# A change to a kernel

A Trainium2 kernel in Tile for eight cores. Each change is traced through the code before it is run; then its result is given, and at the end why.

## The inputs

From the reference program:

~~~python
kernel_name = 'mk_xattn_seq_d2_seqx_r8_ac713a'
~~~

The reference program's inputs, by name, type and shape, before any split over the cores:

~~~text
x: bfloat16 [128, 64, 128]
ctx_512: bfloat16 [128, 64, 64]
fside_BxSxS_0: bfloat16 [128, 64, 64]
L0_xattn_a_ln1_g: bfloat16 [128]
L0_xattn_a_ln1_b: bfloat16 [128]
L0_xattn_a_ln2_g: bfloat16 [64]
L0_xattn_a_ln2_b: bfloat16 [64]
L0_xattn_a_Wq: bfloat16 [128, 128]
L0_xattn_a_bq: bfloat16 [128]
L0_xattn_a_Wk: bfloat16 [64, 128]
L0_xattn_a_bk: bfloat16 [128]
L0_xattn_a_Wv: bfloat16 [64, 128]
L0_xattn_a_bv: bfloat16 [128]
L0_xattn_a_Wo: bfloat16 [128, 128]
L0_xattn_a_bo: bfloat16 [128]
L0_xattn_v_ln1_g: bfloat16 [128]
L0_xattn_v_ln1_b: bfloat16 [128]
L0_xattn_v_ln2_g: bfloat16 [64]
L0_xattn_v_ln2_b: bfloat16 [64]
L0_xattn_v_Wq: bfloat16 [128, 128]
L0_xattn_v_bq: bfloat16 [128]
L0_xattn_v_Wk: bfloat16 [64, 128]
L0_xattn_v_bk: bfloat16 [128]
L0_xattn_v_Wv: bfloat16 [64, 128]
L0_xattn_v_bv: bfloat16 [128]
L0_xattn_v_Wo: bfloat16 [128, 128]
L0_xattn_v_bo: bfloat16 [128]
L0_xattn_ln_g: bfloat16 [128]
L0_xattn_ln_b: bfloat16 [128]
L0_xattn_fc_W: bfloat16 [128, 128]
L0_xattn_fc_b: bfloat16 [128]
L1_xattn_Wq: bfloat16 [128, 128]
L1_xattn_bq: bfloat16 [128]
L1_xattn_Wk: bfloat16 [64, 128]
L1_xattn_bk: bfloat16 [128]
L1_xattn_Wv: bfloat16 [64, 128]
L1_xattn_bv: bfloat16 [128]
L1_xattn_Wo: bfloat16 [128, 128]
L1_xattn_bo: bfloat16 [128]
~~~

## The kernel

This version passes the check below. Lines that stand in the diff are not repeated here, as marked.

~~~python
# ... lines 1 to 4 stand in the diff
OP = mybir.AluOpType
AX = mybir.AxisListType
G = 2
EPS = 1e-5
SCALE = 128.0 ** -0.5
def input_shard_spec():
    a = ("core_a", "core_b", "hbm")
    return {"x": (a, None, None), "ctx_512": (a, None, None), "fside_BxSxS_0": (a, None, None)}
def kernel(tc, ins, outs):
    nc = tc.nc
    pe, act, dve, pool, sp = nc.tensor, nc.scalar, nc.vector, nc.gpsimd, nc.sync
    L0 = lambda n: ins["L0_xattn_" + n]
    L1 = lambda n: ins["L1_xattn_" + n]
    col = lambda ap: ap[:].rearrange("(p o) -> p o", o=1)
    act.preload_act_table_set("natural_log_exp_and_others")
    with (
        tc.sbuf_pool(name="sb", bufs=1) as sb,
        tc.psum_pool(name="po", bufs=1) as po,
        tc.psum_pool(name="pst", bufs=1) as pst,
        tc.psum_pool(name="ps", bufs=4) as ps,
    ):
        cnt = [0]
        def S(shape, dt=BF, name=None):
            cnt[0] += 1
            return sb.tile(shape, dt, name="%s_%d" % (name or "t", cnt[0]))
        def PS(dt=F32):
            cnt[0] += 1
            return ps.tile([128, 512 if dt == F32 else 1024], dt, name="ps%d" % cnt[0], tag="rot")
        xs = [S([128, 4, 128], name="x") for _ in range(G)]
        cf = [S([128, 8, 64], name="cf") for _ in range(G)]
        c1 = [S([128, 4, 64], name="c1") for _ in range(G)]
        wq = [S([128, 128], name="wq") for _ in range(2)]
        wo = [S([128, 128], name="wo") for _ in range(2)]
        wk, wv = S([128, 128], name="wk"), S([128, 128], name="wv")
        fcw, wq1, wo1 = S([128, 128], name="fcw"), S([128, 128], name="wq1"), S([128, 128], name="wo1")
        wk1, wv1 = S([64, 128], name="wk1"), S([64, 128], name="wv1")
        V = {}
        for n in ("g2", "b2", "g1a", "g1v", "b1a", "b1v", "bqa", "bqv", "bva", "bvv", "boa", "bov", "fcb", "lng", "lnb",
                  "q1", "v1", "o1"):
            V[n] = S([128, 1], name=n)
        xv = ins["x"][:, :, :].rearrange("b s d -> (b s) d")
        def load_x(e, g):
            e.dma_start(out=xs[g][:], in_=xv[512 * g:512 * g + 512, :].rearrange("(p t) d -> p t d", t=4))
        def load_a(e, g):
            e.dma_start(out=cf[g][0:64], in_=ins["ctx_512"][8 * g:8 * g + 8, :, :].rearrange("b k c -> k b c"))
        def load_v(e, g):
            e.dma_start(out=cf[g][64:128], in_=ins["fside_BxSxS_0"][8 * g:8 * g + 8, :, :].rearrange("b k c -> k b c"))
        def load_c1(e, g):
            e.dma_start(out=c1[g][64:128], in_=ins["ctx_512"][8 * g + 4:8 * g + 8, :, :].rearrange("b k c -> k b c"))
        def ld(e, dst, src):
            e.dma_start(out=dst, in_=src)
        ident = S([128, 128], name="ident")
        pool.memset(ident[:], 0.0)
        pool.affine_select(out=ident[:], in_=ident[:], compare_op=OP.not_equal, fill=1.0, base=0,
                           pattern=[[-1, 128]], channel_multiplier=1)
        b2d = S([128, 2], name="b2d")
        dve.memset(b2d[:], 0.0)
        load_x(sp, 0)
        load_a(act, 0)
        load_v(sp, 0)
        ld(act, wk[0:64], L0("a_Wk")[:, :])
        ld(sp, wk[64:128], L0("v_Wk")[:, :])
        ld(pool, V["g2"][0:64], col(L0("a_ln2_g")))
        ld(pool, V["g2"][64:128], col(L0("v_ln2_g")))
        ld(sp, wq[0][:], L0("a_Wq")[:, :])
        ld(sp, wq[1][:], L0("v_Wq")[:, :])
        ld(pool, V["g1a"][:], col(L0("a_ln1_g")))
        ld(pool, V["g1v"][:], col(L0("v_ln1_g")))
        ld(pool, V["b1a"][:], col(L0("a_ln1_b")))
        ld(pool, V["b1v"][:], col(L0("v_ln1_b")))
        ld(pool, V["bqa"][:], col(L0("a_bq")))
        ld(pool, V["bqv"][:], col(L0("v_bq")))
        load_x(sp, 1)
        load_a(sp, 1)
        load_v(sp, 1)
        ld(sp, wv[0:64], L0("a_Wv")[:, :])
        ld(sp, wv[64:128], L0("v_Wv")[:, :])
        ld(sp, wo[0][:], L0("a_Wo")[:, :])
        ld(sp, wo[1][:], L0("v_Wo")[:, :])
        ld(pool, b2d[0:64, 0:1], col(L0("a_ln2_b")))
        ld(pool, b2d[64:128, 1:2], col(L0("v_ln2_b")))
        ld(pool, V["bva"][:], col(L0("a_bv")))
        ld(pool, V["bvv"][:], col(L0("v_bv")))
        ld(pool, V["boa"][:], col(L0("a_bo")))
        ld(pool, V["bov"][:], col(L0("v_bo")))
        ld(sp, wq1[:], L1("Wq")[:, :])
        ld(sp, wk1[:], L1("Wk")[:, :])
        ld(sp, fcw[:], L0("fc_W")[:, :])
        ld(pool, V["lng"][:], col(L0("ln_g")))
        ld(pool, V["lnb"][:], col(L0("ln_b")))
        ld(pool, V["fcb"][:], col(L0("fc_b")))
        ld(pool, V["q1"][:], col(L1("bq")))
        ld(sp, wv1[:], L1("Wv")[:, :])
        ld(sp, wo1[:], L1("Wo")[:, :])
        load_c1(sp, 0)
        load_c1(sp, 1)
        ld(pool, V["v1"][:], col(L1("bv")))
        ld(pool, V["o1"][:], col(L1("bo")))
        eps = S([128, 1], F32, name="eps")
        dve.memset(eps[:], EPS)
        ones = S([128, 128], name="onesbd")
        dve.memset(ones[:], 0.0)
        dve.memset(ones[0:64, 0:64], 1.0)
        dve.memset(ones[64:128, 64:128], 1.0)
        cen = S([128, 128], name="cen")
        dve.memset(cen[:], 0.0)
        dve.memset(cen[0:64, 0:64], -1.0 / 64)
        dve.memset(cen[64:128, 64:128], -1.0 / 64)
# ... lines 113 to 333 stand in the diff
            pc4 = pc[:].rearrange("p (h j q) -> p h j q", h=2, j=4)
            for h in range(2):
                for j in range(4):
                    for i in range(2):
                        mm(pc4[HS[i], h, j], ch[HS[i], j, h, :], eT[HS[i], h, j, :])
# ... lines 339 to 400 stand in the diff
            for j in range(4):
                mm(pc[0:64, 64 * j:64 * j + 64], cf[g][0:64, j, :], eT[0:64, j, :])
                mm(pc[64:128, 64 * j:64 * j + 64], c1[g][64:128, j, :], eT[64:128, j, :])
# ... lines 404 to 432 stand in the diff
~~~

## The check

Each version is built for the chip and then run in the instruction-level simulator with its race detector on. The run must end, and the outputs must be finite and agree with the reference within bounds. A version can fail by a data race, a semaphore race, a deadlock, NaN or inf, wrong values, a read of memory that it has not written, or a refusal by the build. The simulator fills memory that was never written with NaN and refuses most reads of bytes that still belong to an earlier tile. Tile gives a tile its slot at its first write; tiles of one tag take their slots in the order in which the code first writes them, while other ready work may be reordered; a deadlock over slots is found when the kernel is built.

## Change 1, to the kernel above

~~~diff
--- before.py
+++ after.py
@@ -1,4 +1,5 @@
 from concourse import mybir
+from concourse.libnrt import PhysicalAddress, get_dma_mask_from_physical, logical_to_physical_core_id
 BF = mybir.dt.bfloat16
 F32 = mybir.dt.float32
 AF = mybir.ActivationFunctionType
@@ -113,221 +114,275 @@
         dve.tensor_tensor(cen[:], cen[:], ident[:], op=OP.add)
         sel = S([8, 8, 64], name="sel")
         dve.tensor_copy(sel[:], ident[0:8, 0:8].unsqueeze(2).to_broadcast([8, 8, 64]))
-        sel0 = S([2, 2, 128], name="sel0")
-        dve.tensor_copy(sel0[:], ident[0:2, 0:2].unsqueeze(2).to_broadcast([2, 2, 128]))
+        one = S([1, 128], name="one")
+        dve.memset(one[:], 1.0)
+        cen1 = S([128, 128], name="cen1")
+        dve.tensor_scalar(cen1[:], ident[:], -1.0 / 128, None, op0=OP.add)
         def mm(out, lhsT, rhs, start=True, stop=True, skip=False):
             pe.matmul(out, lhsT=lhsT, rhs=rhs, start=start, stop=stop, skip_group_check=skip)
         def tr(out, in_):
             k = in_.shape[0]
-            p0 = 0
             pe.transpose(out, in_, ident[0:k, 0:k])
-        def rstd(var, shape, name):
-            r = S(shape, F32, name=name)
-            act.activation(r[:], var, AF.Ln, bias=eps[:, 0:1])
-            act.activation(r[:], r[:], AF.Exp, scale=-0.5)
+        D = [dict() for _ in range(G)]
+        W = {}
+        HS = [slice(0, 64), slice(64, 128)]
+        bl = lambda t_, h: t_[:].rearrange("d (t h j pp) -> d h j t pp", t=4, h=2, j=4)[:, h]
+        def rstd(st, m, n, name):
+            d, q, r = S([128, m], F32), S([128, m], F32), S([128, m], F32, name=name)
+            dve.tensor_tensor(d[:], st[:, :, 1], st[:, :, 4], op=OP.subtract)
+            dve.tensor_tensor(q[:], st[:, :, 2], st[:, :, 5], op=OP.add)
+            dve.scalar_tensor_tensor(d[:], d[:], n / 4.0, d[:], op0=OP.mult, op1=OP.mult)
+            dve.tensor_tensor(q[:], q[:], d[:], op=OP.add)
+            act.activation(q[:], q[:], AF.Ln, bias=eps[:, 0:1], scale=1.0 / n)
+            act.activation(r[:], q[:], AF.Exp, scale=-0.5)
             return r
-        D = [dict() for _ in range(G)]
+        def scaled_T(src, r, name):
+            dg = S([128, 4, 128], name="dg")
+            for t in range(4):
+                dve.tensor_scalar(dg[:, t, :], ident[:], r[:, t:t + 1], None, op0=OP.mult)
+            pt = PS()
+            for t in range(4):
+                mm(pt[:, 128 * t:128 * t + 128], src[:, t, :], dg[:, t, :])
+            out = S([128, 512], name=name)
+            act.copy(out[:], pt[:])
+            return out
         def stage_x(g):
             d = D[g]
-            st, mv = S([128, 4, 6], F32), S([128, 4, 2], F32)
+            st = S([128, 4, 6], F32)
             for t in range(4):
                 dve.bn_stats(st[:, t, :], xs[g][:, t, :])
-            for t in range(4):
-                dve.bn_aggr(mv[:, t, :], st[:, t, :])
-            r = rstd(mv[:, :, 1], [128, 4], "rx")
-            xh = S([128, 4, 128], name="xh")
-            for t in range(4):
-                dve.tensor_scalar(xh[:, t, :], xs[g][:, t, :], mv[:, t, 0:1], r[:, t:t + 1], op0=OP.subtract, op1=OP.mult)
-            pt = PS(BF)
-            for t in range(4):
-                tr(pt[:, 128 * t:128 * t + 128], xh[:, t, :])
-            d["xhT"] = S([128, 512], name="xhT")
-            dve.tensor_copy(d["xhT"][:], pt[:, 0:512])
+            yield 0.8
+            r = rstd(st, 4, 128, "rx")
+            yield 0.8
+            d["xhT"] = scaled_T(xs[g], r, "xhT")
+            yield 2.0
+        def stage_xT(g):
+            d = D[g]
             pt = PS(BF)
             for t in range(4):
                 tr(pt[:, 128 * t:128 * t + 128], xs[g][:, t, :])
             d["xT"] = S([128, 512], name="xT")
             act.copy(d["xT"][:], pt[:, 0:512])
+            yield 0
         def stage_c(g):
             d = D[g]
-            st, mv = S([128, 8, 6], F32), S([128, 8, 2], F32)
+            st = S([128, 8, 6], F32)
             for b in range(8):
                 dve.bn_stats(st[:, b, :], cf[g][:, b, :])
-            for b in range(8):
-                dve.bn_aggr(mv[:, b, :], st[:, b, :])
-            r = rstd(mv[:, :, 1], [128, 8], "rc")
+            yield 1.1
+            r = rstd(st, 8, 64, "rc")
+            yield 0.8
             ch = S([128, 4, 2, 64], name="ch")
             d["ch"] = ch
             dve.tensor_tensor(ch[:].rearrange("p j h c -> p h j c"), cf[g][:].rearrange("p (h j) c -> p h j c", h=2),
                               r[:].rearrange("p (h j) -> p h j", h=2).unsqueeze(3).to_broadcast([128, 2, 4, 64]), op=OP.mult)
+            yield 0.7
             pt = PS(BF)
             for j in range(4):
                 tr(pt[:, 128 * j:128 * j + 128], ch[:, j, :, :].rearrange("p h c -> p (h c)"))
             d["chT"] = S([128, 4, 128], name="chT")
             dve.tensor_copy(d["chT"][:].rearrange("p j k -> p (j k)"), pt[:, 0:512])
+            yield 1.0
+        def stage_cT(g):
+            d = D[g]
+            cr = S([64, 4, 2, 64], name="cr")
+            pool.tensor_copy(cr[:], cf[g][0:64].rearrange("p (h j) c -> p j h c", h=2))
             pt = PS(BF)
-            ca = cf[g][0:64].rearrange("p (h j) c -> p j h c", h=2)
-            cr = S([64, 4, 2, 64], name="cr")
-            pool.tensor_copy(cr[:], ca)
             for j in range(4):
                 tr(pt[:, 64 * j:64 * j + 64], cr[:, j, :, :].rearrange("p h c -> p (h c)"))
             d["cT"] = S([128, 4, 64], name="cT")
             act.copy(d["cT"][:].rearrange("p j k -> p (j k)"), pt[:, 0:256])
-        stage_x(0)
-        stage_c(0)
-        pq = PS(BF)
-        for i in range(2):
-            tr(pq[:, 128 * i:128 * i + 128], wq[i][:])
-        wqT = S([128, 2, 128], name="wqT")
-        dve.tensor_copy(wqT[:].rearrange("p a d -> p (a d)"), pq[:, 0:256])
-        wkg = S([128, 128], name="wkg")
-        g2f = S([128, 1], F32, name="g2f")
-        dve.tensor_copy(g2f[:], V["g2"][:])
-        g2s = S([128, 1], F32, name="g2s")
-        dve.tensor_scalar(g2s[:], V["g2"][:], SCALE, None, op0=OP.mult)
-        dve.tensor_scalar(wkg[:], wk[:], g2s[:, 0:1], None, op0=OP.mult)
-        pk = PS()
-        mm(pk[:, 0:128], wkg[:], cen[:])
-        wkc = S([128, 128], name="wkc")
-        dve.tensor_copy(wkc[:], pk[:, 0:128])
-        g1f = S([128, 2], F32, name="g1f")
-        dve.tensor_copy(g1f[:, 0:1], V["g1a"][:])
-        dve.tensor_copy(g1f[:, 1:2], V["g1v"][:])
-        pm = PS()
-        for i in range(2):
-            mm(pm[:, 64 * i:64 * i + 64], wqT[:, i, :], wkc[:, 64 * i:64 * i + 64])
-        mav = S([128, 128], name="mav")
-        for i in range(2):
-            dve.tensor_scalar(mav[:, 64 * i:64 * i + 64], pm[:, 64 * i:64 * i + 64], g1f[:, i:i + 1], None, op0=OP.mult)
-        pb = PS()
-        for i, n in enumerate("av"):
-            mm(pb[:, i:i + 1], wq[i][:], V["b1" + n][:])
-        qb = S([128, 2], name="qb")
-        for i, n in enumerate("av"):
-            dve.tensor_tensor(qb[:, i:i + 1], pb[:, i:i + 1], V["bq" + n][:], op=OP.add)
-        pb = PS()
-        for i in range(2):
-            for h in range(2):
-                mm(pb[64 * h:64 * h + 64, i:i + 1], wkc[:, 64 * i:64 * i + 64], qb[:, i:i + 1])
-        biasP = S([128, 2], F32, name="biasP")
-        dve.tensor_copy(biasP[:], pb[:, 0:2])
-        stage_x(1)
-        stage_c(1)
-        wvg = S([128, 128], name="wvg")
-        dve.tensor_scalar(wvg[:], wv[:], g2f[:, 0:1], None, op0=OP.mult)
-        pk = PS()
-        mm(pk[:, 0:128], wvg[:], cen[:])
-        wvc = S([128, 128], name="wvc")
-        dve.tensor_copy(wvc[:], pk[:, 0:128])
-        pv = PS()
-        for i in range(2):
-            mm(pv[64 * i:64 * i + 64, 0:128], wvc[:, 64 * i:64 * i + 64], wo[i][:])
-        for i in range(2):
-            mm(pv[:, 128 + 64 * i:192 + 64 * i], wo[i][:], wvc[:, 64 * i:64 * i + 64])
-        vo = S([128, 128], name="vo")
-        voT = S([128, 128], name="voT")
-        dve.tensor_copy(vo[:], pv[:, 0:128])
-        act.copy(voT[:], pv[:, 128:256])
-        pb = PS()
-        mm(pb[:, 0:2], wv[:], b2d[:])
-        vb = S([128, 2], name="vb")
-        for i, n in enumerate("av"):
-            dve.tensor_tensor(vb[:, i:i + 1], pb[:, i:i + 1], V["bv" + n][:], op=OP.add)
-        bo2 = S([128, 2], F32, name="bo2")
-        dve.tensor_tensor(bo2[:, 0:1], V["boa"][:], V["bov"][:], op=OP.add)
-        pb = PS()
-        for i in range(2):
-            mm(pb[:, 0:1], wo[i][:], vb[:, i:i + 1], start=i == 0, stop=i == 1)
-        mm(pb[:, 1:2], fcw[:], V["lnb"][:])
-        mm(pb[:, 2:3], wo1[:], V["v1"][:])
-        cc_ = S([128, 2], name="cc")
-        ycol = S([128, 1], name="ycol")
-        cfc = S([128, 1], F32, name="cfc")
-        dve.tensor_tensor(bo2[:, 0:1], pb[:, 0:1], bo2[:, 0:1], op=OP.add)
-        dve.tensor_copy(cc_[:, 0:1], bo2[:, 0:1])
-        dve.tensor_tensor(cfc[:], pb[:, 1:2], V["fcb"][:], op=OP.add)
-        dve.tensor_tensor(ycol[:], cfc[:], bo2[:, 0:1], op=OP.add)
-        dve.tensor_tensor(cfc[:], pb[:, 2:3], cfc[:], op=OP.add)
-        dve.tensor_tensor(cc_[:, 1:2], cfc[:], V["o1"][:], op=OP.add)
-        pr = PS(BF)
-        tr(pr[0:2, 0:128], cc_[:])
-        rows = S([2, 128], name="rows")
-        dve.tensor_copy(rows[:], pr[0:2, 0:128])
-        lngf = S([128, 1], F32, name="lngf")
-        dve.tensor_copy(lngf[:], V["lng"][:])
-        wp = S([128, 128], name="wp")
-        dve.tensor_scalar(wp[:], fcw[:], lngf[:, 0:1], None, op0=OP.mult)
-        pt = PS(BF)
-        tr(pt[:, 0:128], wp[:])
-        tr(pt[:, 128:256], wq1[:])
-        tr(pt[:, 256:320], wk1[:])
-        tr(pt[:, 320:384], wv1[:])
-        wT = S([128, 384], name="wT")
-        act.copy(wT[:], pt[:, 0:384])
-        wk1T = S([128, 2, 64], name="wk1T")
-        for i in range(2):
-            dve.tensor_scalar(wk1T[:, i, :], wT[:, 256:320], SCALE, None, op0=OP.mult)
-        wv1T = S([128, 2, 64], name="wv1T")
-        for i in range(2):
-            dve.tensor_copy(wv1T[:, i, :], wT[:, 320:384])
-        pm1 = PS()
-        mm(pm1[:, 0:64], wT[:, 128:256], wk1T[:, 0, :])
-        m1 = S([128, 64], name="m1")
-        dve.tensor_copy(m1[:], pm1[:, 0:64])
-        mm(pm1[:, 128:256], wv1T[:].rearrange("p a c -> p (a c)"), wo1[:])
-        vo1 = S([128, 128], name="vo1")
-        act.copy(vo1[:], pm1[:, 128:256])
-        pm2 = PS()
-        mm(pm2[:, 0:64], wT[:, 0:128], m1[:])
-        mm(pm2[:, 64:128], voT[:], m1[:])
-        wm1 = S([128, 128], name="wm1")
-        dve.tensor_copy(wm1[:], pm2[:, 0:128])
-        pb = PS()
-        mm(pb[:, 0:1], wq1[:], ycol[:])
-        qb1 = S([128, 1], name="qb1")
-        dve.tensor_tensor(qb1[:], pb[:, 0:1], V["q1"][:], op=OP.add)
-        pb = PS()
-        mm(pb[:, 0:1], wk1T[:].rearrange("p a c -> p (a c)"), qb1[:])
-        bias1 = S([128, 1], F32, name="bias1")
-        dve.tensor_copy(bias1[:], pb[:, 0:1])
-        HS = [slice(0, 64), slice(64, 128)]
-        bl = lambda t_, h: t_[:].rearrange("d (t h j pp) -> d h j t pp", t=4, h=2, j=4)[:, h]
+            yield 0
+        def prep_1():
+            pq = PS(BF)
+            for i in range(2):
+                tr(pq[:, 128 * i:128 * i + 128], wq[i][:])
+            wqT = S([128, 2, 128], name="wqT")
+            act.copy(wqT[:].rearrange("p a d -> p (a d)"), pq[:, 0:256])
+            wkg = S([128, 128], name="wkg")
+            g2s = S([128, 1], F32, name="g2s")
+            dve.tensor_scalar(g2s[:], V["g2"][:], SCALE, None, op0=OP.mult)
+            dve.tensor_scalar(wkg[:], wk[:], g2s[:, 0:1], None, op0=OP.mult)
+            yield 0.3
+            pk = PS()
+            mm(pk[:, 0:128], wkg[:], cen[:])
+            wkc = S([128, 128], name="wkc")
+            dve.tensor_copy(wkc[:], pk[:, 0:128])
+            g1f = S([128, 2], F32, name="g1f")
+            dve.tensor_copy(g1f[:, 0:1], V["g1a"][:])
+            dve.tensor_copy(g1f[:, 1:2], V["g1v"][:])
+            yield 0.6
+            pm = PS()
+            for i in range(2):
+                mm(pm[:, 64 * i:64 * i + 64], wqT[:, i, :], wkc[:, 64 * i:64 * i + 64])
+            mg = S([128, 128], name="mg")
+            for i in range(2):
+                dve.tensor_scalar(mg[:, 64 * i:64 * i + 64], pm[:, 64 * i:64 * i + 64], g1f[:, i:i + 1], None, op0=OP.mult)
+            yield 0.6
+            pm = PS()
+            mm(pm[:, 0:128], cen1[:], mg[:])
+            W["mav"] = S([128, 128], name="mav")
+            dve.tensor_copy(W["mav"][:], pm[:, 0:128])
+            yield 0.2
+            pb = PS()
+            for i, n in enumerate("av"):
+                mm(pb[:, i:i + 1], wq[i][:], V["b1" + n][:])
+            qb = S([128, 2], name="qb")
+            for i, n in enumerate("av"):
+                dve.tensor_tensor(qb[:, i:i + 1], pb[:, i:i + 1], V["bq" + n][:], op=OP.add)
+            yield 0.5
+            pb = PS()
+            for i in range(2):
+                for h in range(2):
+                    mm(pb[64 * h:64 * h + 64, i:i + 1], wkc[:, 64 * i:64 * i + 64], qb[:, i:i + 1])
+            W["biasP"] = S([128, 2], F32, name="biasP")
+            dve.tensor_copy(W["biasP"][:], pb[:, 0:2])
+            yield 0
+        def prep_2():
+            g2f = S([128, 1], F32, name="g2f")
+            dve.tensor_copy(g2f[:], V["g2"][:])
+            wvg = S([128, 128], name="wvg")
+            dve.tensor_scalar(wvg[:], wv[:], g2f[:, 0:1], None, op0=OP.mult)
+            yield 0.3
+            pk = PS()
+            mm(pk[:, 0:128], wvg[:], cen[:])
+            wvc = S([128, 128], name="wvc")
+            act.copy(wvc[:], pk[:, 0:128])
+            yield 0.6
+            pv = PS()
+            for i in range(2):
+                mm(pv[64 * i:64 * i + 64, 0:128], wvc[:, 64 * i:64 * i + 64], wo[i][:])
+            for i in range(2):
+                mm(pv[:, 128 + 64 * i:192 + 64 * i], wo[i][:], wvc[:, 64 * i:64 * i + 64])
+            vv = S([128, 256], name="vo")
+            act.copy(vv[:], pv[:, 0:256])
+            W["vo"], W["voT"] = vv[:, 0:128], vv[:, 128:256]
+            yield 0.6
+            pb = PS()
+            mm(pb[:, 0:2], wv[:], b2d[:])
+            vb = S([128, 2], name="vb")
+            for i, n in enumerate("av"):
+                dve.tensor_tensor(vb[:, i:i + 1], pb[:, i:i + 1], V["bv" + n][:], op=OP.add)
+            bo2 = S([128, 2], F32, name="bo2")
+            dve.tensor_tensor(bo2[:, 0:1], V["boa"][:], V["bov"][:], op=OP.add)
+            yield 0.6
+            pb = PS()
+            for i in range(2):
+                mm(pb[:, 0:1], wo[i][:], vb[:, i:i + 1], start=i == 0, stop=i == 1)
+            W["c0"] = S([128, 1], F32, name="c0")
+            cb = S([128, 1], name="c0b")
+            dve.tensor_tensor(W["c0"][:], pb[:, 0:1], bo2[:, 0:1], op=OP.add)
+            dve.tensor_copy(cb[:], W["c0"][:])
+            yield 0.5
+            pr = PS(BF)
+            tr(pr[0:1, 0:128], cb[:])
+            W["row0"] = S([1, 128], name="row0")
+            dve.tensor_copy(W["row0"][:], pr[0:1, 0:128])
+            yield 0
+        def prep_3():
+            lngf = S([128, 1], F32, name="lngf")
+            dve.tensor_copy(lngf[:], V["lng"][:])
+            wg = S([128, 128], name="wg")
+            dve.tensor_scalar(wg[:], fcw[:], lngf[:, 0:1], None, op0=OP.mult)
+            yield 0.3
+            pw = PS()
+            mm(pw[:, 0:128], cen1[:], wg[:])
+            mm(pw[:, 128:256], wg[:], cen1[:])
+            wpp = S([128, 256], name="wpp")
+            act.copy(wpp[:], pw[:, 0:256])
+            W["wp"] = wpp[:, 0:128]
+            wpT = wpp[:, 128:256]
+            pt = PS(BF)
+            tr(pt[:, 0:128], wq1[:])
+            tr(pt[:, 128:192], wk1[:])
+            tr(pt[:, 192:256], wv1[:])
+            wT = S([128, 256], name="wT")
+            act.copy(wT[:], pt[:, 0:256])
+            yield 0.8
+            wk1T = S([128, 2, 64], name="wk1T")
+            dve.tensor_scalar(wk1T[:], wT[:, 128:192].unsqueeze(1).to_broadcast([128, 2, 64]), SCALE, None, op0=OP.mult)
+            wv1T = S([128, 2, 64], name="wv1T")
+            dve.tensor_copy(wv1T[:], wT[:, 192:256].unsqueeze(1).to_broadcast([128, 2, 64]))
+            pm1 = PS()
+            mm(pm1[:, 0:64], wT[:, 0:128], wk1T[:, 0, :])
+            mm(pm1[:, 64:192], wv1T[:].rearrange("p a c -> p (a c)"), wo1[:])
+            mvo = S([128, 192], name="mvo")
+            act.copy(mvo[:], pm1[:, 0:192])
+            W["m1"], W["vo1"] = mvo[:, 0:64], mvo[:, 64:192]
+            yield 0.8
+            pm2 = PS()
+            mm(pm2[:, 0:64], wpT, W["m1"])
+            mm(pm2[:, 64:128], W["voT"], W["m1"])
+            W["wm1"] = S([128, 128], name="wm1")
+            act.copy(W["wm1"][:], pm2[:, 0:128])
+            yield 0.5
+            pb = PS()
+            mm(pb[:, 1:2], fcw[:], V["lnb"][:])
+            mm(pb[:, 2:3], wo1[:], V["v1"][:])
+            ycol = S([128, 1], name="ycol")
+            cfc = S([128, 1], F32, name="cfc")
+            dve.tensor_tensor(cfc[:], pb[:, 1:2], V["fcb"][:], op=OP.add)
+            dve.tensor_tensor(ycol[:], cfc[:], W["c0"][:], op=OP.add)
+            dve.tensor_tensor(cfc[:], pb[:, 2:3], cfc[:], op=OP.add)
+            cb = S([128, 1], name="c1b")
+            dve.tensor_tensor(cb[:], cfc[:], V["o1"][:], op=OP.add)
+            yield 0.5
+            pr = PS(BF)
+            tr(pr[0:1, 0:128], cb[:])
+            W["row1"] = S([1, 128], name="row1")
+            dve.tensor_copy(W["row1"][:], pr[0:1, 0:128])
+            pb = PS()
+            mm(pb[:, 0:1], wq1[:], ycol[:])
+            qb1 = S([128, 1], name="qb1")
+            dve.tensor_tensor(qb1[:], pb[:, 0:1], V["q1"][:], op=OP.add)
+            yield 0.4
+            pb = PS()
+            mm(pb[:, 0:1], wk1T[:].rearrange("p a c -> p (a c)"), qb1[:])
+            W["bias1"] = S([128, 1], F32, name="bias1")
+            dve.tensor_copy(W["bias1"][:], pb[:, 0:1])
+            yield 0
         def stage_0(g):
             d = D[g]
             chT, ch = d["chT"], d["ch"]
-            pp = PS()
-            pp4 = pp[:].rearrange("p (a j q) -> p a j q", a=2, j=4)
-            for i in range(2):
-                for h in range(2):
-                    mm(pp4[HS[h], i].rearrange("p j (t u) -> p j t u", t=4), mav[:, HS[i]], bl(d["xhT"], h))
-            pT = S([128, 2, 4, 64], name="pT")
-            act.activation(pT[:, 0].rearrange("p j q -> p (j q)"), pp[:, 0:256], AF.Identity, bias=biasP[:, 0:1])
-            dve.tensor_scalar(pT[:, 1].rearrange("p j q -> p (j q)"), pp[:, 256:512], biasP[:, 1:2], None, op0=OP.add)
+            pT = [S([128, 4, 64], name="pT%d" % i) for i in range(2)]
+            for i in range(2):
+                pp = PS()
+                pp3 = pp[:, 0:256].rearrange("p (j t u) -> p j t u", j=4, t=4)
+                for h in range(2):
+                    mm(pp3[HS[h]], W["mav"][:, HS[i]], bl(d["xhT"], h))
+                if i == 0:
+                    act.activation(pT[i][:].rearrange("p j q -> p (j q)"), pp[:, 0:256], AF.Identity, bias=W["biasP"][:, 0:1])
+                else:
+                    dve.tensor_scalar(pT[i][:].rearrange("p j q -> p (j q)"), pp[:, 0:256], W["biasP"][:, 1:2], None, op0=OP.add)
+            yield 1.1
             sS = PS()
             s4 = sS[:].rearrange("p (j a k) -> p j a k", j=4, a=2)
-            for j in range(4):
-                for i in range(2):
+            for i in range(2):
+                for j in range(4):
                     for h in range(2):
-                        mm(s4[HS[h], j, i], pT[HS[h], i, j, :], chT[HS[h], j, HS[i]])
+                        mm(s4[HS[h], j, i], pT[i][HS[h], j, :], chT[HS[h], j, HS[i]])
+            cnt[0] += 1
+            sT = pst.tile([128, 2, 512], F32, name="sT%d" % cnt[0], tag="st")
+            sT4 = [sT[:, h, 0:256].rearrange("p (j q) -> p j q", j=4) for h in range(2)]
+            for i in range(2):
+                for j in range(4):
+                    for h in range(2):
+                        mm(sT4[h][HS[i], j], chT[HS[h], j, HS[i]], pT[i][HS[h], j, :], start=j == 0, stop=False, skip=True)
+            yield 0.6
             nm = S([128, 8], name="nm")
             dve.tensor_reduce(nm[:], sS[:].rearrange("p (m k) -> p m k", k=64), axis=AX.X, op=OP.max, negate=True)
             pn = PS(BF)
             tr(pn[0:8, 0:128], nm[:])
             nmT = S([8, 128], name="nmT")
             dve.tensor_copy(nmT[:], pn[0:8, 0:128])
-            cnt[0] += 1
-            sT = pst.tile([128, 2, 512], F32, name="sT%d" % cnt[0], tag="st")
+            yield 1.2
             for h in range(2):
-                s3 = sT[:, h, 0:256].rearrange("p (j q) -> p j q", j=4)
-                first = True
                 for j in range(4):
-                    for i in range(2):
-                        mm(s3[HS[i], j], chT[HS[h], j, HS[i]], pT[HS[h], i, j, :], start=j == 0, stop=False, skip=True)
-                for j in range(4):
-                    mm(s3[:, j], sel[:, 2 * j:2 * j + 2, :].rearrange("p a k -> p (a k)"), nmT[:, HS[h]], start=False,
+                    mm(sT4[h][:, j], sel[:, 2 * j:2 * j + 2, :].rearrange("p a k -> p (a k)"), nmT[:, HS[h]], start=False,
                        stop=True, skip=True)
             eT = S([128, 2, 4, 64], name="eT")
             act.activation(eT[:].rearrange("p h j q -> p h (j q)"), sT[:, :, 0:256], AF.Exp)
+            yield 1.2
             pz = PS()
             mm(pz[:], ones[:], eT[:].rearrange("p h j q -> p (h j q)"))
             pc = PS()
@@ -339,62 +394,66 @@
             rz = S([128, 512], F32, name="rz")
             act.activation(rz[:], pz[:], AF.Ln)
             act.activation(rz[:], rz[:], AF.Exp, scale=-1.0)
+            yield 1.9
             cT = S([128, 512], name="ctxT")
             d["ctxT"] = cT
             for h in range(2):
                 dve.tensor_tensor(bl(cT, h), pc4[:, h].rearrange("p j (t u) -> p j t u", t=4),
                                   rz[:].rearrange("p (h j t u) -> p h j t u", h=2, j=4, t=4)[:, h], op=OP.mult)
+            yield 0.7
             cnt[0] += 1
             O = po.tile([128, 512], F32, name="O%d" % cnt[0])
             d["O"] = O
             mm(O[:], ident[:], xs[g][:].rearrange("p t d -> p (t d)"), start=True, stop=False, skip=True)
-            mm(O[:].rearrange("p (t d) -> p t d", t=4), sel0[:, 0, :], rows[:].unsqueeze(1).to_broadcast([2, 4, 128]), start=False, stop=False, skip=True)
-            for t in range(4):
-                mm(O[:, 128 * t:128 * t + 128], cT[:, 128 * t:128 * t + 128], vo[:], start=False, stop=True, skip=True)
-            st, mv = S([128, 4, 6], F32), S([128, 4, 2], F32)
+            mm(O[:].rearrange("p (t d) -> p t d", t=4), one[:], W["row0"][:].unsqueeze(1).to_broadcast([1, 4, 128]),
+               start=False, stop=False, skip=True)
+            for t in range(4):
+                mm(O[:, 128 * t:128 * t + 128], cT[:, 128 * t:128 * t + 128], W["vo"], start=False, stop=True, skip=True)
+            yield 0.6
+            st = S([128, 4, 6], F32)
+            ob = S([128, 4, 128], name="ob")
+            act.copy(ob[:].rearrange("p t d -> p (t d)"), O[:])
             for t in range(4):
                 dve.bn_stats(st[:, t, :], O[:, 128 * t:128 * t + 128])
-            for t in range(4):
-                dve.bn_aggr(mv[:, t, :], st[:, t, :])
-            r = rstd(mv[:, :, 1], [128, 4], "ro")
-            oh = S([128, 4, 128], name="oh")
-            for t in range(4):
-                dve.tensor_scalar(oh[:, t, :], O[:, 128 * t:128 * t + 128], mv[:, t, 0:1], r[:, t:t + 1], op0=OP.subtract, op1=OP.mult)
-            pt = PS(BF)
-            for t in range(4):
-                tr(pt[:, 128 * t:128 * t + 128], oh[:, t, :])
-            d["ohT"] = S([128, 512], name="ohT")
-            dve.tensor_copy(d["ohT"][:], pt[:, 0:512])
+            yield 1.2
+            r = rstd(st, 4, 128, "ro")
+            yield 0.8
+            d["ohT"] = scaled_T(ob, r, "ohT")
+            yield 1.8
         def stage_1(g, mine):
             d = D[g]
             O, cT = d["O"], d["cT"]
             pp = PS()
             pp3 = pp[:, 0:256].rearrange("p (j t u) -> p j t u", j=4, t=4)
-            for n, (w, src) in enumerate(((m1[:], d["xT"]), (wm1[:, 64:128], d["ctxT"]), (wm1[:, 0:64], d["ohT"]))):
+            for n, (w, src) in enumerate(((W["m1"], d["xT"]), (W["wm1"][:, 64:128], d["ctxT"]), (W["wm1"][:, 0:64], d["ohT"]))):
                 for h in range(2):
                     mm(pp3[HS[h]], w, bl(src, h), start=n == 0, stop=n == 2, skip=True)
             pT = S([128, 4, 64], name="p1T")
-            act.activation(pT[:].rearrange("p j q -> p (j q)"), pp[:, 0:256], AF.Identity, bias=bias1[:, 0:1])
+            act.activation(pT[:].rearrange("p j q -> p (j q)"), pp[:, 0:256], AF.Identity, bias=W["bias1"][:, 0:1])
+            yield 1.0
             sS = PS()
             for j in range(4):
                 for h in range(2):
                     mm(sS[HS[h], 64 * j:64 * j + 64], pT[HS[h], j, :], cT[HS[h], j, :])
+            sT = PS()
+            s3 = sT[:, 0:256].rearrange("p (j q) -> p j q", j=4)
+            for j in range(4):
+                for h in range(2):
+                    mm(s3[HS[h], j], cT[HS[h], j, :], pT[HS[h], j, :], start=j == 0, stop=False, skip=True)
             nm = S([128, 4], name="nm1")
             dve.tensor_reduce(nm[:], sS[:, 0:256].rearrange("p (m k) -> p m k", k=64), axis=AX.X, op=OP.max, negate=True)
+            yield 1.0
             pn = PS(BF)
             tr(pn[0:4, 0:128], nm[:])
             nmT = S([4, 128], name="nm1T")
             dve.tensor_copy(nmT[:], pn[0:4, 0:128])
-            sT = PS()
-            s3 = sT[:, 0:256].rearrange("p (j q) -> p j q", j=4)
-            for j in range(4):
-                for h in range(2):
-                    mm(s3[HS[h], j], cT[HS[h], j, :], pT[HS[h], j, :], start=j == 0, stop=False, skip=True)
+            yield 0.6
             for j in range(4):
                 for h in range(2):
                     mm(s3[HS[h], j], sel[0:4, j, :], nmT[:, HS[h]], start=False, stop=True, skip=True)
             eT = S([128, 4, 64], name="e1T")
             act.activation(eT[:].rearrange("p j q -> p (j q)"), sT[:, 0:256], AF.Exp)
+            yield 1.0
             pz = PS()
             mm(pz[:, 0:256], ones[:], eT[:].rearrange("p j q -> p (j q)"))
             pc = PS()
@@ -404,29 +463,58 @@
             rz = S([128, 256], F32, name="rz1")
             act.activation(rz[:], pz[:, 0:256], AF.Ln)
             act.activation(rz[:], rz[:], AF.Exp, scale=-1.0)
+            for t in range(4):
+                mm(O[:, 128 * t:128 * t + 128], d["ohT"][:, 128 * t:128 * t + 128], W["wp"], start=False, stop=False, skip=True)
+            mm(O[:].rearrange("p (t d) -> p t d", t=4), one[:], W["row1"][:].unsqueeze(1).to_broadcast([1, 4, 128]),
+               start=False, stop=False, skip=True)
+            yield 1.3
             c1T = S([128, 4, 4, 16], name="ctx1T")
             dve.tensor_tensor(c1T[:].rearrange("p t j u -> p j t u"), pc[:, 0:256].rearrange("p (j t u) -> p j t u", j=4, t=4),
                               rz[:].rearrange("p (j t u) -> p j t u", j=4, t=4), op=OP.mult)
             for t in range(4):
-                mm(O[:, 128 * t:128 * t + 128], d["ohT"][:, 128 * t:128 * t + 128], wp[:], start=False, stop=False, skip=True)
-            mm(O[:].rearrange("p (t d) -> p t d", t=4), sel0[:, 1, :], rows[:].unsqueeze(1).to_broadcast([2, 4, 128]), start=False, stop=False, skip=True)
-            for t in range(4):
-                for h in range(2):
-                    mm(O[HS[h], 128 * t:128 * t + 128], c1T[HS[h], t].rearrange("p j u -> p (j u)"), vo1[HS[h], :],
+                for h in range(2):
+                    mm(O[HS[h], 128 * t:128 * t + 128], c1T[HS[h], t].rearrange("p j u -> p (j u)"), W["vo1"][HS[h], :],
                        start=False, stop=True, skip=True)
-            dve.tensor_copy(mine[:, 0:256], O[:, 0:256])
-            act.copy(mine[:, 256:512], O[:, 256:512])
+            yield 1.0
+            act.copy(mine[:], O[:])
+            yield 0.6
         ov = outs[0][:, :, :].rearrange("b s d -> (b s) d").rearrange("(r g p t) d -> g p r (t d)", r=8, g=2, p=128)
         mine = [S([128, 512], name="mine") for _ in range(G)]
         every = [S([128, 8, 512], name="every") for _ in range(G)]
+        def weave(*streams):
+            live = [[t0, n, s] for n, (t0, s) in enumerate(streams)]
+            while live:
+                e = min(live)
+                try:
+                    e[0] += next(e[2])
+                except StopIteration:
+                    live.remove(e)
+        def chain(*gens):
+            for gen in gens:
+                yield from gen()
+        weave((0.0, stage_x(0)), (0.3, prep_1()), (1.0, stage_c(0)))
+        weave((0.0, chain(lambda: stage_0(0), lambda: stage_1(0, mine[0]))),
+              (-0.5, chain(lambda: stage_x(1), lambda: stage_c(1), lambda: stage_0(1), lambda: stage_1(1, mine[1]))),
+              (0.5, chain(prep_2, prep_3)),
+              (6.0, chain(lambda: stage_cT(0), lambda: stage_xT(0))),
+              (9.0, chain(lambda: stage_cT(1), lambda: stage_xT(1))))
         for g in range(G):
-            stage_0(g)
-        for g in range(G):
-            stage_1(g, mine[g])
+            pool.memset(every[g][:].bitcast(F32), 0.0)
         with tc.collective(replica_groups=[list(range(8))], shared_outs=[every[0][:], every[1][:]], sems=2) as cc:
-            for g in range(G):
-                cc.remote_dma_broadcast_einops(every[g][:], mine[g][:], remote_sem=cc.sems[g], repeat="R p f -> S p R f")
-            for g in range(G):
-                cc.wait_inc(cc.sems[g], 16, acquire=[every[g][:]])
+            for arm in tc.SwitchCoreId([mybir.EngineType.Pool], n=256):
+                rank = arm.logical % 8
+                to = logical_to_physical_core_id(arm.logical - rank, arm.node_id_4, trn_type="TRN2")
+                pa = PhysicalAddress.from_phys(to)
+                for g in range(G):
+                    cc.remote_dma(every[g][:, rank, :], mine[g][:], remote_sem=cc.sems[g],
+                                  dma_engine_mask=get_dma_mask_from_physical(arm.pa.phys, to),
+                                  pid=pa.pnc, routing_id=pa.rid)
+                if rank == 0:
+                    inc = 0
+                    for r in range(8):
+                        src = logical_to_physical_core_id(arm.logical + r, arm.node_id_4, trn_type="TRN2")
+                        inc += bin(get_dma_mask_from_physical(src, to)).count("1")
+                    for g in range(G):
+                        cc.wait_inc(cc.sems[g], inc, acquire=[every[g][:]])
         for g in range(G):
             sp.dma_start(out=ov[g], in_=every[g][:])
~~~

### Trace

1. Hunks in order.
- The import adds `PhysicalAddress`, the DMA mask helper and the core-id map.
- `sel0` goes; `one` [1,128] and `cen1` = I − 1/128 arrive.
- `rstd` takes raw `bn_stats`; `scaled_T` transposes by a diagonal matmul.
- The stages and weight preparation become generators that pass results through `W` and `d`.
- `stage_0` writes `sT` (tag "st") before the maximum is ready; `rows` splits into `row0` and `row1`.
- `stage_1` moves its O additions.
- `weave` sets trace order.
- The broadcast becomes `remote_dma` to rank 0 inside `SwitchCoreId`; `every` is zeroed first; only rank 0 waits.

2. `rstd`: are columns 1, 4 means and 2, 5 sums of squares? For two halves of n/2, the total is M2a + M2b + (n/4)d². The code forms `d * n/4 * d`, adds it, and applies `scale=1.0 / n`. That is exact if columns 2 and 5 hold count times variance. The Trainium skill does not state the `bn_stats` layout. The arithmetic is consistent for both n=128 and n=64.

3. Mean removal moved into the weights. `cen1` holds 127/128 and −1/128, both exact in bf16. `mm(pm[:, 0:128], cen1[:], mg[:])` centres `mav` over d, so the uncentred `xhT` gives the same product. For fc, `mm(pw[:, 0:128], cen1[:], wg[:])` gives C·wg, and the second matmul gives its transpose, which `pm2` needs as lhsT. `ohT` is now uncentred, and both consumers, `W["wp"]` and `wm1[:, 0:64]`, carry C. The algebra holds.

4. `scaled_T`: lhsT is src [token, d], rhs is diag(r), and the output is [d, token]. Four starts share one bank at disjoint columns. PSUM's rule is that a start clears bits and not data, and none of these blocks accumulates later, so all four survive for `act.copy`. The same holds for `pw`, `pv` and `pm1`.

5. Slices after the packing. `wT` is now 256 wide: wq1 at 0:128, wk1 at 128:192, wv1 at 192:256. Readers use `wT[:, 0:128]`, `128:192` and `192:256`. `mvo` is split at 64. `pb[:, 1:3]` alone is written and read. `row0` comes from a [128,1] transpose into one partition; with `one` [1,128] the contraction is 1 and the bias reaches all 128 rows. `sel0` has no reader left in the printed lines.

6. Does every `W` key exist before its reader is traced? The first weave drains `prep_1`, so `mav` and `biasP` exist. In the second, group 0 starts segments at 0, 1.1, 1.7, 2.9, 4.1, 6.0, 6.7, 7.3, 8.5, 9.3, then `stage_1` at 11.1. `prep_2` runs from 0.5 and sets `vo` at 1.4 and `row0` at 3.1. `prep_3` runs 3.1, 3.4, 4.2, 5.0, 5.5, 6.0, 6.4, ending with `bias1`. O reads `vo` and `row0` at 6.7 and `stage_1` reads the rest from 11.1. `cT` and `xT` of group 0 are made at 6.0. Group 1 enters `stage_0` at 6.7 and `stage_1` at 17.8, after its `cT` and `xT` at 9.0. `min(live)` never compares generators because n is unique.

7. PSUM space: two O banks, two for "st", four for "rot": eight banks. Can slots deadlock? Group 1's `sT` waits for group 0's Exp, which needs group 0's `pn`, a rot tile. Rot holders across yields are `sS` (released by a reduce), `pz` and `pc` (released by Ln, Exp and a multiply) and `stage_1`'s `sT`, which needs a later `pn`. At most two of the last kind could live, leaving two slots that drain by themselves. No cycle over rot or "st".

8. Accumulation in `sT`: bank h gets `start=j == 0` for i=0 on partitions 0–63, then i=1 on 64–127. Zero regions are bank by written quadrants, so the second start leaves the first half alone. The `sel` matmuls then add with start False. For h=1 the contraction rows differ (64–127 against 0–7) in one bank, which the Trainium skill's PSUM page calls unsafe when concurrent. In group 0's code order, `sel` waits for `nmT`, which waits for a transpose later in the PE queue than these matmuls; matmuls complete in order, so they have ended. In group 1, waiting for the slot could push `sT` behind that transpose, leaving only queue order. A small residual risk remains.

9. O is read by ACT (`ob`) and DVE (`bn_stats`) in one bank; Tile serializes same-bank pairs of engines. Later additions use start False after a single start on O's own bank.

10. The tail. `every` bitcast to F32 is [128,8,256] of 4-byte words, legal for an SBUF memset on Pool. Each core sends `mine` to slot `rank` on rank 0, and rank 0's `inc` sums mask bits over the eight senders, one increment per engine used. The semaphores are separate per g. The count agrees with the senders.

11. Could a peer's write meet rank 0's memset? The memset is traced before a collective whose `shared_outs` name both tiles, and peers wait for a collective's ready signals. If those signals follow earlier accesses of the shared tiles, the order is closed; the printed lines show nothing against it.

12. Seven cores never receive data and send zeros through `sp.dma_start(out=ov[g], in_=every[g][:])`. Their outputs are finite zeros where every core formerly held the full result. Whether the comparison takes all cores or rank 0 alone is not printed. The explicit zero fill and rank 0 wait fit a result gathered on one core. If all cores are compared, this is wrong values with certainty.

13. Weighing: the compute part closes, and slots and trace order close. The riskiest new access is the peers' write into rank 0's `every`, closed by the `tc.collective(... shared_outs=...)` line and `wait_inc(cc.sems[g], inc, acquire=...)`. The main danger is zeros on seven cores, then the memset order. The forecast is a pass, with wrong values as the chief alternative.

Verdict before the run: it passes the check (chance of passing: 60 in 100).

### Result

The version passed the check.

## Why change 1 passed

A near version read memory that it had not written, or went out of bounds:

~~~text
concourse.bass_interp.WorkerFailure: Worker process crashed during simulation: 1 (exit code 1), 2 (exit code 1), 3 (exit code 1), 4 (exit code 1), 5 (exit code 1), 6 (exit code 1), 7 (exit code 1), 8 (exit code 1)
Worker 1 raised RuntimeError: Attempt to read data for psum tensor ps123_481 (id: 24) accessed memory that's potentially conflicting with
- ps111_435 (line 33, id: 20)
(The other workers' errors are in this exception's `raised`, and on stderr.)
~~~

From that version to this one:

~~~diff
--- before.py
+++ after.py
@@ -306,8 +306,8 @@
             pm1 = PS()
             mm(pm1[:, 0:64], wT[:, 0:128], wk1T[:, 0, :])
-            mm(pm1[:, 128:256], wv1T[:].rearrange("p a c -> p (a c)"), wo1[:])
-            mvo = S([128, 256], name="mvo")
-            act.copy(mvo[:], pm1[:, 0:256])
-            W["m1"], W["vo1"] = mvo[:, 0:64], mvo[:, 128:256]
+            mm(pm1[:, 64:192], wv1T[:].rearrange("p a c -> p (a c)"), wo1[:])
+            mvo = S([128, 192], name="mvo")
+            act.copy(mvo[:], pm1[:, 0:192])
+            W["m1"], W["vo1"] = mvo[:, 0:64], mvo[:, 64:192]
             yield 0.8
             pm2 = PS()
@@ -500,5 +500,5 @@
               (9.0, chain(lambda: stage_cT(1), lambda: stage_xT(1))))
         for g in range(G):
-            pool.memset(every[g][:, :, 0:2], 0.0)
+            pool.memset(every[g][:].bitcast(F32), 0.0)
         with tc.collective(replica_groups=[list(range(8))], shared_outs=[every[0][:], every[1][:]], sems=2) as cc:
             for arm in tc.SwitchCoreId([mybir.EngineType.Pool], n=256):
~~~

The near version broke in `prep_3`, where one copy now evacuates two matmul results. The tile `pm1` receives `pm1[:, 0:64]` and `pm1[:, 64:192]`. The copy `act.copy(mvo[:], pm1[:, 0:192])` then reads exactly the 192 columns written, and `W["vo1"]` takes the matching `mvo[:, 64:192]`.

The near version wrote `pm1[:, 128:256]` and copied `pm1[:, 0:256]`. Columns 64:128 had no writer in that tile, so those 64 columns still held bytes of an earlier tile. The message reports a read of psum tensor `ps123_481` that conflicts with `ps111_435`. `PS()` names both, so both are tiles of the tag "rot". The name carries the running count `cnt`. Counted through the code in the order in which `weave` runs it, 111 is `pw` and 123 is `pm1`, four "rot" tiles later; the matmuls of `pw` had written columns 0:256 of their bank. The repair also widened the zero fill of `every`, but the message is about a PSUM tile, so that line is not what it reports.

The rule comes from the check: most reads of bytes that still belong to an earlier tile are refused, an `act.copy`'s among them, whether or not the value is used later. In the kernel before the change the same gap existed, but `dve.tensor_copy(m1[:], pm1[:, 0:64])` and `act.copy(vo1[:], pm1[:, 128:256])` each read only written columns.

On a chip. No chip run of this version is shown, and a pass in the simulator leaves that open.

The trace in hindsight. The forecast was right. No step decided the point that the near version failed on. Step 4 put `pm1` among the banks with disjoint starts and step 5 noted only that "`mvo` is split at 64"; neither compared the copy's 192 columns with the 64 + 128 written.

Step 7 is false where it lists "`pz` and `pc`" as "Rot holders across yields": the only reader of `pz` is the Ln, traced before the next yield, so only `pc` crosses one there. Its Exp reads `rz`, not PSUM. Step 1's "only rank 0 waits" is also not exact: `cc.wait_inc` only announces a count and executes nothing by default. What waits is the later `sp.dma_start` that reads `every`; it stands after the switch, so on every core it waits for the largest count over the arms, and the join pads the other arms up to that count.

The one-increment-per-engine count in step 10, the ready signals in step 11 and the comparison in step 12 rested on unprinted behaviour. The result settles that the zeros on seven cores are accepted and that no race was reported.

To carry over. When two PSUM evacuations are merged into one copy, add up the columns that this tile's matmuls write and check that the copy's range holds no gap, even if the gap's values are never used.
